# A change to a kernel

A Trainium2 kernel in raw Bass. Each change is traced through the code before it is run; then its result is given, and at the end why.

## The inputs

From the reference program:

~~~python
kernel_name = 'mk_macaron_d1_jaxref_r8_3621d6'
_drawn_inputs = setup_inputs
def setup_inputs(seed: int=0):
    np.random.seed(seed)
    _w = jnp.asarray
    def _L0_attn_setup():
        import jax, jax.numpy as jnp
        import numpy as np
        B, N, DE, H, DH = (2, 128, 128, 16, 64)
        DK = H * DH
        MIN_EXP = -30.0
        EPS = 0.0001
        key = jax.random.key(seed)
        ks = jax.random.split(key, 8)
        def g(i, shape, sc=1.0):
            return jax.random.normal(ks[i], shape, jnp.float32) * sc
        freqs = 10000.0 ** (-np.arange(DH // 2, dtype=np.float64) / (DH // 2))
        omega = jnp.asarray(np.tile(freqs[None, :], (H, 1)), jnp.float32)
        return {'x': g(0, (B, N, DE)), 'Wq': g(1, (DE, 2 * DK), 1.0 / np.sqrt(DE)), 'Wk': g(2, (DE, 2 * DK), 1.0 / np.sqrt(DE)), 'Wv': g(3, (DE, 2 * DK), 1.0 / np.sqrt(DE)), 'Wo': g(4, (2 * DK, DE), 1.0 / np.sqrt(2 * DK)), 'omega': omega, 'mu_raw': g(5, (H,)) - 2.0, 'sigma_raw': g(6, (H,)), 'eta_raw': jnp.ones((H,), jnp.float32), 'gamma_raw': jnp.ones((H,), jnp.float32), 'tau': jnp.ones((H,), jnp.float32), 'nu_raw': jnp.ones((H,), jnp.float32) * 4.0}
    _L0_attn_in = _L0_attn_setup()
    def _L0_ffn_setup():
        import jax, jax.numpy as jnp
        import numpy as np
        B, S, D = (4, 256, 128)
        E, K = (8, 2)
        H = 176
        key = jax.random.key(seed)
        kx, kr, k1, k2, k3 = jax.random.split(key, 5)
        s = 0.02
        return {'x': jax.random.normal(kx, (B, S, D), dtype=jnp.float32), 'w_router': jax.random.normal(kr, (E, D), dtype=jnp.float32) * s, 'w1': jax.random.normal(k1, (E, D, H), dtype=jnp.float32) * s, 'w2': jax.random.normal(k2, (E, H, D), dtype=jnp.float32) * s, 'w3': jax.random.normal(k3, (E, D, H), dtype=jnp.float32) * s}
    _L0_ffn_in = _L0_ffn_setup()
    _d = {'L0_attn_x': _L0_attn_in['x'], 'L0_attn_Wq': _L0_attn_in['Wq'], 'L0_attn_Wk': _L0_attn_in['Wk'], 'L0_attn_Wv': _L0_attn_in['Wv'], 'L0_attn_Wo': _L0_attn_in['Wo'], 'L0_attn_omega': _L0_attn_in['omega'], 'L0_attn_mu_raw': _L0_attn_in['mu_raw'], 'L0_attn_sigma_raw': _L0_attn_in['sigma_raw'], 'L0_attn_eta_raw': _L0_attn_in['eta_raw'], 'L0_attn_gamma_raw': _L0_attn_in['gamma_raw'], 'L0_attn_tau': _L0_attn_in['tau'], 'L0_attn_nu_raw': _L0_attn_in['nu_raw'], 'L0_ffn_w_router': _L0_ffn_in['w_router'], 'L0_ffn_w1': _L0_ffn_in['w1'], 'L0_ffn_w2': _L0_ffn_in['w2'], 'L0_ffn_w3': _L0_ffn_in['w3']}
    _x0 = _d['L0_attn_x']
    _d['L0_attn_x'] = jax.random.normal(jax.random.fold_in(jax.random.key(seed), 1), (8, 512, 128), dtype=_x0.dtype)
    del _x0
    return _d
def setup_inputs(seed=0):
    import zlib
    import numpy as np
    out = dict(_drawn_inputs(seed))
    spreads = {'L0_attn_eta_raw': (1.0, 0.6),
     'L0_attn_gamma_raw': (1.0, 0.6),
     'L0_attn_tau': (1.0, 0.2),
     'L0_attn_nu_raw': (4.0, 0.6)}
    factors = {'L0_ffn_w_router': 8.0, 'L0_ffn_w1': 8.0, 'L0_ffn_w2': 8.0, 'L0_ffn_w3': 8.0}
    for name, (base, spread) in spreads.items():
        noise = np.random.default_rng([zlib.crc32(name.encode()), seed]).standard_normal(out[name].shape)
        drawn = base * np.exp(spread * noise) if base else spread * noise
        out[name] = jnp.asarray(drawn.astype(out[name].dtype))
    for name, factor in factors.items():
        out[name] = (out[name] * factor).astype(out[name].dtype)
    return out
~~~

## The kernel

This version passes the check below. Parts that the changes do not touch are left out, as marked.

~~~python
from contextlib import ExitStack
import numpy as np
import concourse.bass as bass
from concourse import mybir
F32 = mybir.dt.float32
F32R = mybir.dt.float32r
ALU = mybir.AluOpType
ACT = mybir.ActivationFunctionType
AX = mybir.AxisListType
P = 128
D = 128
B, N = 8, 512
TILES = N // P
TT = B * TILES
H, DH = 16, 64
NE, FH = 8, 176
HC = NE * FH // P
# ... lines 18 to 22 left out
HIGHEST = 3.0e38
# ... lines 24 to 28 left out
TWO_PI_HI, TWO_PI_MID = 6.28125, 0.0019350051879882812
TWO_PI_LO = float(2 * np.pi - TWO_PI_HI - TWO_PI_MID)
ROUND_MAGIC = 12582912.0
PI_BELOW = 3.1415925
def wait(eng, sem, value):
    if not (isinstance(value, int) and value <= 0):
        eng.wait_ge(sem, value)
def apart(eng, passed):
    eng.sem_inc(passed, 1)
def mm3(pe, out, lhs, rhs, start, stop):
    pe.matmul(out, lhs[1], rhs[0], start=start, stop=False)
    pe.matmul(out, lhs[0], rhs[1], start=False, stop=False)
    return pe.matmul(out, lhs[0], rhs[0], start=False, stop=stop)
# ... lines 42 to 59 left out
def dense_phase(nc, s, layer):
    first, last_phase = layer == 0, layer == 1
    tag = f"_d{layer}"
    with ExitStack() as ctx:
        sb = lambda name, shape, dt=F32: ctx.enter_context(nc.sbuf_tensor(name + tag, shape, dt))
        sem = lambda name: ctx.enter_context(nc.semaphore(name + tag))
        silu = sb("silu", [P, 2, N])
        gated = sb("gated", [P, 2, N])
        hid = sb("hid", [P, 2, N])
# ... lines 69 to 82 stand in the diff
        y_slot, y_out, y_turned, x_done, stored = (sem(n) for n in (
# ... lines 84 to 93 stand in the diff
            w2_raw = raw[:, 2 * HC * P:3 * HC * P]
            wv_raw = raw[:, 0:H * P].rearrange("p (h k) -> p h k", h=H)
            wo_raw = raw[:, H * P:2 * H * P].rearrange("p (h k) -> p h k", h=H)
            wr_raw = sb("wr_raw", [P, NE])
# ... lines 98 to 100 left out
            wvT = sb("wvT", [P, N])
# ... lines 102 to 104 left out
            angle, cos_t, sin_t, nsin_t = (sb(n, [P, 4, N]) for n in ("angle", "cos_t", "sin_t", "nsin_t"))
            head_sem, wr_in, ident_in, w13_in, w2_in, angle_in, cst_in, wvo_in = (sem(n) for n in (
                "head_sem", "wr_in", "ident_in", "w13_in", "w2_in", "angle_in", "cst_in", "wvo_in"))
            sm_e, sm_ln, wr_hi, wr_lo, w13_hi, w13_lo, w2_hi, w2_lo = (sem(n) for n in (
                "sm_e", "sm_ln", "wr_hi", "wr_lo", "w13_hi", "w13_lo", "w2_hi", "w2_lo"))
            wv_t, wv_sb, wp_mm, wp_hi, wp_lo = (sem(n) for n in ("wv_t", "wv_sb", "wp_mm", "wp_hi", "wp_lo"))
            ang_done, turns_done, wrap_done, abs_done, cos_done, sin_done, trig_out = (sem(n) for n in (
                "ang_done", "turns_done", "wrap_done", "abs_done", "cos_done", "sin_done", "trig_out"))
            stats_raw = sem("stats_raw")
            x_in = [sem(f"x_in{q}") for q in range(4)]
# ... lines 115 to 134 stand in the diff
                    return b
            return None
        def group_of(b):
# ... lines 138 to 145 stand in the diff
            if first:
                x_d = s.x.rearrange("b (i p) d -> p (b i) d", p=P)
                def load_x(q):
                    sp.dma_start(s.x_sb[:, q * 8:(q + 1) * 8, :], x_d[:, q * 8:(q + 1) * 8, :]).then_inc(x_in[q], 16)
# ... lines 150 to 177 left out
            else:
                for c in range(B):
                    sp.wait_ge(x_done, c + 1)
                    sp.dma_start(s.out.rearrange("b (i p) d -> p b i d", p=P)[:, c],
                                 s.x_sb[:, c * TILES:(c + 1) * TILES, :]).then_inc(stored, 16)
                sp.wait_ge(stored, 16 * B)
# ... lines 184 to 218 stand in the diff
                c, k, par = e // HC, e % HC, e % 2
                hid_cols = slice(k * P, (k + 1) * P)
                up_cols = slice((HC + k) * P, (HC + k + 1) * P)
                toks = slice(c * N, (c + 1) * N)
                xT = (s.xT[0][:, toks], s.xT[1][:, toks])
# ... lines 224 to 231 left out
            def down(e):
                c, k, par = e // HC, e % HC, e % 2
                if first and c == 0:
                    pe.wait_ge(w2_lo, 1 + sum(k >= lo for lo, hi in PIECES2[1:]))
# ... lines 236 to 241 stand in the diff
                pe.wait_ge(y_out, c + 1)
                for k in range(TILES):
                    last = pe.transpose(y_bank[c % 2][:, k * P:(k + 1) * P], yT[:, k * P:(k + 1) * P], s.ident[:])
# ... lines 245 to 260 stand in the diff
                pe.wait_ge(ident_in, 16)
            turn_x(0, y_bank[0])
            turn_x(1, y_bank[1])
            if first:
                pe.wait_ge(wr_lo, 1)
            route(0)
# ... lines 267 to 294 stand in the diff
                if e + 2 < SLOTS:
# ... lines 296 to 299 left out
                    turn_y(c - 1)
# ... lines 301 to 308 stand in the diff
                par = e % 2
# ... lines 310 to 312 left out
            def copy_out(c):
                a.wait_ge(y_slot, (c + 1) * HC)
                wait(a, y_turned, c)
# ... lines 316 to 325 stand in the diff
                a.activation(s.xT[0][:, b * N:(b + 1) * N], bank, ACT.Copy).then_inc(xhi_done, 1)
            def exponentials(g):
                n = (GROUPS[g][1] - GROUPS[g][0]) * TILES
                a.wait_ge(gap_done, g + 1)
                a.activation(e_s[:, 0:n], gap[:, 0:n], ACT.Exp).then_inc(exp_done, 1)
            def expand(b):
                a.wait_ge(w_done, group_of(b) + 1)
# ... lines 333 to 342 stand in the diff
                             ACT.Copy).then_inc(w13_hi, 1)
            def down_high(n):
                cols = slice(PIECES2[n][0] * P, PIECES2[n][1] * P)
                a.activation(s.w2s[0][:, cols], w2_raw[:, cols], ACT.Copy).then_inc(w2_hi, 1)
            def angles(g):
# ... lines 348 to 357 stand in the diff
                a.activation(cos_t[:, g], cos_t[:, g], ACT.Sin, bias=half_pi[:], scale=-1.0).then_inc(cos_done, 1)
            nc.scalar.preload_act_table_set("natural_log_exp_and_others")
            if first:
                a.wait_ge(sm_e, 1)
                a.activation(sc[:, 0, 0:H], head_in[:, 0], ACT.Exp, scale=-1.0).then_inc(sm_ln, 1)
                a.activation(sc[:, 2], sc[:, 1], ACT.Exp, scale=-1.0).then_inc(sm_ln, 1)
                a.wait_ge(sm_e, 2)
                a.activation(sc[:, 4], sc[:, 3], ACT.Ln).then_inc(sm_ln, 1)
# ... lines 366 to 375 stand in the diff
                a.wait_ge(w13_in, 32)
# ... lines 377 to 380 left out
            if first:
                a.wait_ge(w2_in, 16)
# ... lines 383 to 390 stand in the diff
                    do_silu(e + 1)
                a.wait_ge(hid_done, e + 1)
                wait(a, y_slot, e - 1)
                a.activation(hid_hi[:, par], hid[:, par], ACT.Copy).then_inc(hi_done, 1)
                if c > 0 and k == COPY:
# ... lines 396 to 455 stand in the diff
                g.wait_ge(w13_hi, n + 1)
                g.tensor_tensor(halves[1], w13_raw[:, :, cols], halves[0].bitcast(F32),
                                ALU.subtract).then_inc(w13_lo, 1)
            def down_low(n):
                cols = slice(PIECES2[n][0] * P, PIECES2[n][1] * P)
# ... lines 461 to 477 stand in the diff
                weights_low(2)
                down_low(0)
                down_low(1)
            for e in range(SLOTS):
                par = e % 2
                g.wait_ge(hi_done, e + 1)
# ... lines 484 to 507 stand in the diff
            def step(ins):
                count[0] += 1
                ins.then_inc(dve, 1)
                v.wait_ge(dve, count[0])
            ts, tt, stt = v.tensor_scalar, v.tensor_tensor, v.scalar_tensor_tensor
# ... lines 513 to 517 left out
            def aggregate(b0, b1):
                v.wait_ge(stats_raw, b1)
                for t in range(b0 * TILES, b1 * TILES):
                    last = v.bn_aggr(s.mv[:, t, :], stats[:, t, :])
# ... lines 522 to 534 stand in the diff
                    t = b * TILES + q
                    last = ts(xn[:, j % 2, q], s.x_sb[:, t, :], s.mv[:, t, 0:1], rstd[:, t:t + 1],
                              ALU.subtract, ALU.mult)
                last.then_inc(xn_dve, 1)
            def low(j, bank):
                b = j % B
                cols = slice(b * N, (b + 1) * N)
                v.wait_ge(xhi_done, j + 1)
                tt(s.xT[1][:, cols], bank, s.xT[0][:, cols].bitcast(F32), ALU.subtract).then_inc(xlo_done, 1)
            wide = lambda x, n: x.unsqueeze(2).broadcast_to([P, n, NE])
            flat = lambda x: x.rearrange("p t e -> p (t e)")
            def size(g):
# ... lines 547 to 584 stand in the diff
                tt(gated[:, par], u_bank[par], silu[:, par], ALU.mult).then_inc(gated_done, 1)
# ... lines 586 to 595 stand in the diff
                tt(xc, y_bank[c % 2].rearrange("p (a b) -> p a b", a=TILES), xc, ALU.add).then_inc(x_done, 1)
            def moments_out(c):
                v.wait_ge(x_done, c + 1)
# ... lines 599 to 601 left out
            def aggregate_out(c):
                aggregate_from = B + c + 1
                v.wait_ge(stats_raw, aggregate_from)
                for t in range(c * TILES, (c + 1) * TILES):
# ... lines 606 to 618 stand in the diff
                raw = head_in[:, 1:5].rearrange("p a h -> p (a h)")
                step(ts(sc[:, 5], raw, -1.0, None, ALU.mult))
                step(tt(sc[:, 1], sc[:, 5], raw, ALU.max))
# ... lines 622 to 668 left out
            if first:
# ... lines 670 to 674 left out
                moments(1)
# ... lines 676 to 699 stand in the diff
            gate(0)
            if first:
                moments(2)
                moments(3)
            for e in range(SLOTS):
                c, k = e // HC, e % HC
                weigh(e)
                if e + 1 < SLOTS:
# ... lines 708 to 753 stand in the diff
                    aggregate_out(c - 1)
                if e == 20:
# ... lines 756 to 798 stand in the diff
        sb = lambda name, shape, dt=F32: ctx.enter_context(nc.sbuf_tensor(name, shape, dt))
        sem = lambda name: ctx.enter_context(nc.semaphore(name))
# ... lines 801 to 807 left out
        wqk = [[sb(f"wqk_{half}{k}", [P, 2 * P], F32R) for half in ("hi", "lo")] for k in range(2)]
# ... lines 809 to 829 left out
        S = {n: sem(n) for n in names.split()}
        trig_in = (S["trig_in0"], S["trig_in1"])
        block = ctx.enter_context(nc.Block())
        both = lambda t: t[:].unsqueeze(1).broadcast_to([P, 2, N])
# ... lines 834 to 920 left out
            def values(i, r):
                b = r % B
                if live(i, r + 1):
                    wait(pe, S["qn_done"], i * 16 + r + 2)
                    wait(pe, S["norm_done"], i * 16 + r + 2)
                wo = tuple(w[:, bass.ds((i * 2 + r // B) * P, 2 * P)] for w in s.wp)
                for J in range(TILES):
                    t = slice((b * TILES + J) * P, (b * TILES + J + 1) * P)
                    last = mm3(pe, s.pV[:, 2 * J * P:2 * (J + 1) * P], (s.xT[0][:, t], s.xT[1][:, t]), wo, True, True)
                last.then_inc(S["v_done"], 1)
# ... lines 931 to 1052 left out
            def spread(i, r):
                n, par = i * 16 + r, parity(r)
                wait(g, S["decay_done"], i * 2 + r // B + 1)
                wait(g, S["norm_done"], n + 1)
                wait(g, S["w_done"], n)
                for I in ORDER:
                    last = g.tensor_tensor(ek[:, span(I)], decay[par][:, span(I)], knorm[:, 0:(I + 1) * P], ALU.mult)
                last.then_inc(S["ek_done"], 1)
# ... lines 1061 to 1105 left out
                v.scalar_tensor_tensor(s.pS[:, 0:SW], s.pS[:, 0:SW], -2.0, ek[:], ALU.mult, ALU.add).then_inc(S["w_done"], 1)
# ... lines 1107 to 1169 left out
def program(nc, args, out):
    with ExitStack() as ctx:
        sb = lambda name, shape, dt=F32: ctx.enter_context(nc.sbuf_tensor(name, shape, dt))
# ... lines 1173 to 1175 left out
        s.x_sb = sb("x_sb", [P, TT, D])
        s.xT = [sb(f"xT_{h}", [P, B * N], F32R) for h in ("hi", "lo")]
# ... lines 1178 to 1184 stand in the diff
        s.ones = sb("ones", [P, P])
        s.dist = sb("dist", [P, SW])
        s.upper = sb("upper", [P, P])
        s.prio = sb("prio", [P, NE])
        s.pS = ps("pS", [P, 3 * N])
        s.pQK = ps("pQK", [P, 2 * N])
        s.pV = ps("pV", [P, 2 * N])
        s.p5, s.p6, s.p7 = s.pV[:, 0:N], s.pV[:, N:2 * N], ps("p7", [P, N])
# ... lines 1193 to 1232 left out
~~~

## The check

Each version is built for the chip and then run in the instruction-level simulator with its race detector on. The run must end, and the outputs must be finite and agree with the reference within bounds. A version can fail by a data race, a semaphore race, a deadlock, NaN or inf, wrong values, a read of memory that it has not written, or a refusal by the build. The simulator fills memory that was never written with NaN and refuses most reads of bytes that still belong to an earlier tile.

## Change 1, to the kernel above

~~~diff
--- before.py
+++ after.py
@@ -69,14 +69,12 @@
         hid_hi = sb("hid_hi", [P, 2, N], F32R)
         hid_lo = sb("hid_lo", [P, 2, N], F32R)
         yT = sb("yT", [P, N])
-        wb = sb("wb", [P, 4, N])
         wexp = sb("wexp", [P, 2, TILES, NE, P // NE])
         xn = sb("xn", [P, 2, TILES, P])
-        var, rstd, tmp = sb("var", [P, TT]), sb("rstd", [P, TT]), sb("tmp", [P, TT])
+        var, root_y, rstd, shift = (sb(n, [P, TT]) for n in ("var", "root_y", "rstd", "shift"))
         GT = 3 * TILES
         sm = sb("sm", [P, 4, GT])
-        gap, e_s, rest = sb("gap", [P, GT, NE]), sb("e_s", [P, GT, NE]), sb("rest", [P, GT, NE])
-        pick = sb("pick", [P, 2, GT, NE])
+        gap, e_s, second = (sb(n, [P, GT, NE]) for n in ("gap", "e_s", "second"))
         w = sb("w", [P, TT, NE])
         guw_done, silu_done, gated_done, hid_done, hi_done, lo_done = (sem(n) for n in (
             "guw_done", "silu_done", "gated_done", "hid_done", "hi_done", "lo_done"))
@@ -84,10 +82,10 @@
             "y_slot", "y_out", "y_turned", "x_done", "stored"))
         var_done, ln_done, root_done, rstd_done, dve = (sem(n) for n in (
             "var_done", "ln_done", "root_done", "rstd_done", "dve"))
-        xn_dve, xn_pool, xt_done, xhi_done, xlo_done = (sem(n) for n in (
-            "xn_dve", "xn_pool", "xt_done", "xhi_done", "xlo_done"))
-        logit_done, gap_done, exp_done, w_done, wexp_dve, wexp_act, wb_done, wb_copied = (sem(n) for n in (
-            "logit_done", "gap_done", "exp_done", "w_done", "wexp_dve", "wexp_act", "wb_done", "wb_copied"))
+        xn_dve, xn_act, xt_done, xhi_done, xlo_done = (sem(n) for n in (
+            "xn_dve", "xn_act", "xt_done", "xhi_done", "xlo_done"))
+        logit_done, gap_done, exp_done, w_done, wexp_dve, wexp_act, wb_done = (sem(n) for n in (
+            "logit_done", "gap_done", "exp_done", "w_done", "wexp_dve", "wexp_act", "wb_done"))
         if first:
             raw = sb("raw", [P, 3 * HC * P])
             w13_raw = raw[:, 0:2 * HC * P].rearrange("p (a c) -> p a c", a=2)
@@ -115,20 +113,29 @@
         g_bank = (s.pS[:, 0:N], s.pQK[:, 0:N])
         u_bank = (s.pS[:, N:2 * N], s.pQK[:, N:2 * N])
         y_bank = (s.p6[:], s.p7[:])
-        route_bank, extra_bank = s.pS[:, 2 * N:3 * N], s.p5[:]
-        logits = route_bank[:, 0:GT * NE].rearrange("p (t e) -> p t e", e=NE)
+        w_bank = (s.p5[:], s.pS[:, 2 * N:3 * N])
         SLOTS = B * HC
         COPY, TURN, ADD, STATS, AGGR = range(1, 6)
         GROUPS = ((0, 2), (2, 5), (5, 8))
-        TURN_AT = {2: 8, 3: 10, 4: 12, 5: 30, 6: 32, 7: 34}
-        ROUTE_AT = (None, 14, 36)
-        EXPAND_AT = {2: 20, 3: 22, 4: 25, 5: 42, 6: 44, 7: 47}
-        SPREAD_AT = {2: 21, 3: 24, 4: 26, 5: 43, 6: 46, 7: 48}
-        EXP_AT = (None, 15, 39)
-        AGAIN_AT = {0: 49, 1: 51, 2: 53, 3: 76, 4: 78, 5: 83} if first else {}
-        VALUE_AT = (16, 26, 55, 62) if first else ()
+        TURN_AT = {2: 6, 3: 8, 4: 10, 5: 38, 6: 40, 7: 42}
+        LOGIT_AT = {2: 12, 3: 12, 4: 13, 5: 45, 6: 45, 7: 46}
+        ROUTE_AT = (None, 13, 46)
+        EXP_AT = (None, 14, 47)
+        EXPAND_AT = {b: (b - 1) * HC + 8 for b in range(2, B)}
+        SPREAD_AT = {b: (b - 1) * HC + 9 for b in range(1, B)}
+        AGAIN_AT = {0: 51, 1: 53, 2: 62, 3: 76, 4: 82, 5: 84} if first else {}
+        VALUE_AT = (24, 34, 56, 67) if first else ()
         PIECES = ((0, 2), (2, 5), (5, HC))
         PIECES2 = ((0, 3), (3, HC))
+        def turn_bank(j, e):
+            return y_bank[(e // HC + 1) % 2]
+        def value_bank(g):
+            return w_bank[(VALUE_AT[g] // HC + 1) % 2]
+        def scratch(g):
+            bank = w_bank[(1, 0, 1)[g]]
+            n = (GROUPS[g][1] - GROUPS[g][0]) * TILES
+            part = lambda lo: bank[:, lo * GT * NE:lo * GT * NE + n * NE].rearrange("p (t e) -> p t e", e=NE)
+            return bank[:, 0:n * 2 * NE].rearrange("p (t a e) -> p t a e", a=2, e=NE), part(2), part(3), part(4)
         def at(table, e):
             for b, slot in table.items():
                 if slot == e:
@@ -138,8 +145,8 @@
             return sum(b >= lo for lo, hi in GROUPS) - 1
         def tiles(b0, b1):
             return slice(b0 * TILES, b1 * TILES)
-        def values_before(e):
-            return sum(slot + 2 < e for slot in VALUE_AT)
+        def turned_before(e):
+            return 2 + sum(slot < e for slot in (*TURN_AT.values(), *AGAIN_AT.values()))
         block = ctx.enter_context(nc.Block())
         @block.sync
         def _(sp):
@@ -184,35 +191,35 @@
         @block.tensor
         def _(pe):
             def turn_x(j, bank):
-                pe.wait_ge(xn_pool, j + 1)
+                pe.wait_ge(xn_act, j + 1)
                 if j < 2:
                     pe.wait_ge(xn_dve, j + 1)
-                elif j < 2 * B - 1:
+                else:
                     pe.wait_ge(xlo_done, j)
-                else:
-                    pe.wait_ge(xn_dve, 3)
-                    pe.wait_ge(wb_copied, B)
                 for q in range(TILES):
                     last = pe.transpose(bank[:, q * P:(q + 1) * P], xn[:, j % 2, q], s.ident[:])
                 last.then_inc(xt_done, 1)
             def route(b):
                 g = group_of(b)
+                both = scratch(g)[0]
                 pe.wait_ge(xlo_done, b + 1)
-                wait(pe, wb_copied, GROUPS[g][0])
+                if g > 0:
+                    pe.wait_ge(hid_done, LOGIT_AT[GROUPS[g][0]] // HC * HC)
                 for q in range(TILES):
                     toks = slice((b * TILES + q) * P, (b * TILES + q + 1) * P)
-                    last = mm3(pe, logits[:, (b - GROUPS[g][0]) * TILES + q], (s.xT[0][:, toks], s.xT[1][:, toks]),
-                               (s.wr[0][:], s.wr[1][:]), True, True)
+                    out = both[:, (b - GROUPS[g][0]) * TILES + q]
+                    pe.matmul(out.rearrange("p a e -> p (a e)"), s.xT[0][:, toks], s.wr[:],
+                              start=True, stop=False)
+                    last = pe.matmul(out[:, 0], s.xT[1][:, toks], s.wr[:, 0:NE], start=False, stop=True)
                 last.then_inc(logit_done, 1)
-            def spread(b, bank):
+            def spread(b):
                 if b == 0:
                     pe.wait_ge(wexp_dve, 1)
                 else:
                     pe.wait_ge(wexp_act, b)
-                if b > 1:
-                    pe.wait_ge(wb_copied, b)
+                    wait(pe, hid_done, (b - 1) * HC)
                 for q in range(TILES):
-                    last = pe.transpose(bank[:, q * P:(q + 1) * P],
+                    last = pe.transpose(w_bank[b % 2][:, q * P:(q + 1) * P],
                                         wexp[:, b % 2, q].rearrange("p e j -> p (e j)"), s.ident[:])
                 last.then_inc(wb_done, 1)
             def products(e):
@@ -236,6 +243,7 @@
                 pe.wait_ge(lo_done, e + 1)
                 if k == 0:
                     wait(pe, x_done, c - 1)
+                    pe.wait_ge(xlo_done, turned_before(e - 1))
                 mm3(pe, y_bank[c % 2], tuple(w[:, k * P:(k + 1) * P] for w in s.w2s),
                     (hid_hi[:, par], hid_lo[:, par]), k == 0, k == HC - 1).then_inc(y_slot, 1)
             def turn_y(c):
@@ -245,16 +253,14 @@
                 last.then_inc(y_turned, 1)
             def value_turn(g):
                 pe.wait_ge(wvo_in, 32)
-                wait(pe, wp_lo, g)
-                pe.wait_ge(xlo_done, 2)
-                pe.wait_ge(wb_copied, 1)
+                pe.wait_ge(hid_done, VALUE_AT[g] // HC * HC)
                 for k in range(4):
-                    last = pe.transpose(extra_bank[:, k * P:(k + 1) * P], wv_raw[:, g * 4 + k], s.ident[:])
+                    last = pe.transpose(value_bank(g)[:, k * P:(k + 1) * P], wv_raw[:, g * 4 + k], s.ident[:])
                 last.then_inc(wv_t, 1)
             def value_product(g):
                 pe.wait_ge(wv_sb, g + 1)
                 for k in range(4):
-                    last = pe.matmul(extra_bank[:, k * P:(k + 1) * P], wvT[:, k * P:(k + 1) * P], wo_raw[:, g * 4 + k],
+                    last = pe.matmul(value_bank(g)[:, k * P:(k + 1) * P], wvT[:, k * P:(k + 1) * P], wo_raw[:, g * 4 + k],
                                      start=True, stop=True)
                 last.then_inc(wp_mm, 1)
             if first:
@@ -267,28 +273,26 @@
             route(1)
             products(0)
             products(1)
-            spread(0, extra_bank)
-            spread(1, route_bank)
+            spread(0)
             for e in range(SLOTS):
                 c, k = e // HC, e % HC
                 b = at(TURN_AT, e)
                 if b is not None:
-                    wait(pe, wb_copied, 1)
-                    if first:
-                        wait(pe, wp_lo, values_before(e))
-                    turn_x(b, extra_bank)
+                    wait(pe, x_done, e // HC)
+                    turn_x(b, turn_bank(b, e))
                 b = at(AGAIN_AT, e)
                 if b is not None:
-                    wait(pe, wp_lo, values_before(e))
-                    turn_x(B + b, extra_bank)
-                b = at(TURN_AT, e - 2)
-                if b is not None:
-                    route(b)
+                    wait(pe, x_done, e // HC)
+                    turn_x(B + b, turn_bank(b, e))
+                for b, slot in LOGIT_AT.items():
+                    if slot == e:
+                        route(b)
                 b = at(SPREAD_AT, e)
                 if b is not None:
-                    spread(b, route_bank)
+                    if b in (GROUPS[1][0] + 1, GROUPS[2][0] + 1):
+                        pe.wait_ge(w_done, group_of(b) + 1)
+                    spread(b)
                 if e in VALUE_AT:
-                    pe.wait_ge(xlo_done, sum(slot < e for slot in (*TURN_AT.values(), *AGAIN_AT.values())) + 2)
                     value_turn(VALUE_AT.index(e))
                 if e - 2 in VALUE_AT:
                     value_product(VALUE_AT.index(e - 2))
@@ -301,8 +305,9 @@
             down(SLOTS - 1)
             turn_y(B - 1)
             if first:
-                turn_x(B + 6, extra_bank)
-                turn_x(B + 7, route_bank)
+                pe.wait_ge(hid_done, SLOTS)
+                turn_x(B + 6, w_bank[0])
+                turn_x(B + 7, w_bank[1])
         @block.scalar
         def _(a):
             def do_silu(e):
@@ -316,10 +321,20 @@
                 a.activation(yT[:], y_bank[c % 2], ACT.Copy, scale=0.5).then_inc(y_out, 1)
             def root(n, b0, b1):
                 a.wait_ge(var_done, n + 1)
-                a.activation(rstd[:, tiles(b0, b1)], var[:, tiles(b0, b1)], ACT.Ln).then_inc(ln_done, 1)
+                a.activation(root_y[:, tiles(b0, b1)], var[:, tiles(b0, b1)], ACT.Ln).then_inc(ln_done, 1)
                 a.wait_ge(ln_done, n + 1)
-                a.activation(rstd[:, tiles(b0, b1)], rstd[:, tiles(b0, b1)], ACT.Exp,
+                a.activation(root_y[:, tiles(b0, b1)], root_y[:, tiles(b0, b1)], ACT.Exp,
                              scale=-0.5).then_inc(root_done, 1)
+            def normalise(j, q0, q1):
+                b = j % B
+                if q0 == 0:
+                    wait(a, xt_done, j - 1)
+                for q in range(q0, q1):
+                    t = b * TILES + q
+                    last = a.activation(xn[:, j % 2, q], s.x_sb[:, t, :], ACT.Identity,
+                                        bias=shift[:, t:t + 1], scale=rstd[:, t:t + 1])
+                if q1 == TILES:
+                    last.then_inc(xn_act, 1)
             def high(j, bank):
                 b = j % B
                 a.wait_ge(xt_done, j + 1)
@@ -333,10 +348,6 @@
                 wait(a, wb_done, b - 1)
                 a.activation(wexp[:, b % 2], w[:, tiles(b, b + 1)].unsqueeze(3).broadcast_to([P, TILES, NE, P // NE]),
                              ACT.Copy).then_inc(wexp_act, 1)
-            def keep_spread(b, bank):
-                a.wait_ge(wb_done, b + 1)
-                wait(a, hid_done, (b - 3) * HC)
-                a.activation(wb[:, b % 4], bank, ACT.Copy).then_inc(wb_copied, 1)
             def weights_high(n):
                 cols = slice(PIECES[n][0] * P, PIECES[n][1] * P)
                 a.activation(s.w13[0][:].rearrange("p (a c) -> p a c", a=2)[:, :, cols], w13_raw[:, :, cols],
@@ -348,10 +359,10 @@
                 a.wait_ge(angle_in, 32)
                 a.activation(angle[:, g], t_row[:], ACT.Identity, scale=omega[:, g:g + 1]).then_inc(ang_done, 1)
             def magnitude(g):
-                a.wait_ge(wrap_done, 4 * (g + 1))
+                a.wait_ge(wrap_done, 6 * (g + 1))
                 a.activation(cos_t[:, g], angle[:, g], ACT.Abs).then_inc(abs_done, 1)
             def sine(g, out, scale):
-                a.wait_ge(wrap_done, 4 * (g + 1))
+                a.wait_ge(wrap_done, 6 * (g + 1))
                 a.activation(out[:, g], angle[:, g], ACT.Sin, scale=scale).then_inc(sin_done, 1)
             def cosine(g):
                 a.wait_ge(abs_done, g + 1)
@@ -366,10 +377,13 @@
                 a.wait_ge(sm_e, 3)
                 a.activation(sc[:, 10, 0:H], sc[:, 8, 3 * H:4 * H], ACT.Ln).then_inc(sm_ln, 1)
                 a.wait_ge(wr_in, 32)
-                a.activation(s.wr[0][:], wr_raw[:], ACT.Copy).then_inc(wr_hi, 1)
+                a.activation(s.wr[:, 0:NE], wr_raw[:], ACT.Copy).then_inc(wr_hi, 1)
                 root(0, 0, 2)
             else:
                 root(0, 0, B)
+            a.wait_ge(rstd_done, 1)
+            normalise(0, TILES // 2, TILES)
+            normalise(1, TILES // 2, TILES)
             high(0, y_bank[0])
             high(1, y_bank[1])
             if first:
@@ -383,8 +397,6 @@
                 for n in range(len(PIECES2)):
                     down_high(n)
             expand(1)
-            keep_spread(0, extra_bank)
-            keep_spread(1, route_bank)
             for e in range(SLOTS):
                 c, k, par = e // HC, e % HC, e % 2
                 if e + 1 < SLOTS:
@@ -396,60 +408,59 @@
                     copy_out(c - 1)
                 b = at(TURN_AT, e)
                 if b is not None:
-                    high(b, extra_bank)
+                    high(b, turn_bank(b, e))
                 b = at(AGAIN_AT, e)
                 if b is not None:
-                    high(B + b, extra_bank)
+                    high(B + b, turn_bank(b, e))
                 b = at(EXPAND_AT, e)
                 if b is not None:
                     expand(b)
-                b = at(SPREAD_AT, e)
-                if b is not None:
-                    keep_spread(b, route_bank)
-                if first and e == 5:
-                    root(1, 2, B)
+                if first and e == 2:
+                    root(1, 2, 5)
                 if e in EXP_AT:
-                    if first and e == EXP_AT[2]:
-                        root(2, 0, 3)
+                    if first:
+                        root(EXP_AT.index(e) + 1, *((5, B), (0, 3))[EXP_AT.index(e) - 1])
                     exponentials(EXP_AT.index(e))
                 if first and e == 72:
-                    root(3, 3, 6)
+                    root(4, 3, 6)
+                for j0, table in ((0, TURN_AT), (B, AGAIN_AT)):
+                    b = at(table, e + 2)
+                    if b is not None:
+                        if first:
+                            a.wait_ge(rstd_done, (2 if b < 5 else 3) if j0 == 0 else 4 + b // 3)
+                        normalise(j0 + b, 0, TILES // 2)
+                    b = at(table, e + 1)
+                    if b is not None:
+                        normalise(j0 + b, TILES // 2, TILES)
                 for g in range(4 if first else 0):
-                    if e == (6, 7, 9, 11)[g]:
+                    if e == (0, 1, 3, 12)[g]:
                         angles(g)
-                    if e == (31, 50, 59, 69)[g]:
+                    if e == (24, 43, 54, 66)[g]:
                         magnitude(g)
-                    if e == (33, 52, 60, 70)[g]:
+                    if e == (27, 44, 55, 70)[g]:
                         sine(g, sin_t, 1.0)
-                    if e == (35, 54, 61, 71)[g]:
+                    if e == (28, 46, 64, 71)[g]:
                         sine(g, nsin_t, -1.0)
-                    if e == (36, 58, 63, 73)[g]:
+                    if e == (29, 48, 65, 73)[g]:
                         cosine(g)
                 if e - 1 in VALUE_AT:
                     a.wait_ge(wv_t, VALUE_AT.index(e - 1) + 1)
                     wait(a, wp_mm, VALUE_AT.index(e - 1))
-                    a.activation(wvT[:], extra_bank, ACT.Copy).then_inc(wv_sb, 1)
+                    a.activation(wvT[:], value_bank(VALUE_AT.index(e - 1)), ACT.Copy).then_inc(wv_sb, 1)
                 if e - 2 in VALUE_AT:
                     g = VALUE_AT.index(e - 2)
                     a.wait_ge(wp_mm, g + 1)
-                    a.activation(s.wp[0][:, g * N:(g + 1) * N], extra_bank, ACT.Copy).then_inc(wp_hi, 1)
+                    a.activation(s.wp[0][:, g * N:(g + 1) * N], value_bank(g), ACT.Copy).then_inc(wp_hi, 1)
             copy_out(B - 1)
             if first:
-                root(4, 6, B)
-                high(B + 6, extra_bank)
-                high(B + 7, route_bank)
+                root(5, 6, B)
+                a.wait_ge(rstd_done, 6)
+                normalise(B + 6, 0, TILES)
+                normalise(B + 7, 0, TILES)
+                high(B + 6, w_bank[0])
+                high(B + 7, w_bank[1])
         @block.gpsimd
         def _(g):
-            def normalise(j, q0, q1):
-                b = j % B
-                if q0 == 0 or j < 2:
-                    wait(g, xt_done, j - 1)
-                for q in range(q0, q1):
-                    t = b * TILES + q
-                    last = g.tensor_scalar(xn[:, j % 2, q], s.x_sb[:, t, :], s.mv[:, t, 0:1], rstd[:, t:t + 1],
-                                           ALU.subtract, ALU.mult)
-                if q1 == TILES:
-                    last.then_inc(xn_pool, 1)
             def weights_low(n):
                 cols = slice(PIECES[n][0] * P, PIECES[n][1] * P)
                 halves = tuple(w[:].rearrange("p (a c) -> p a c", a=2)[:, :, cols] for w in s.w13)
@@ -461,17 +472,6 @@
                 g.wait_ge(w2_hi, n + 1)
                 g.tensor_tensor(s.w2s[1][:, cols], w2_raw[:, cols], s.w2s[0][:, cols].bitcast(F32),
                                 ALU.subtract).then_inc(w2_lo, 1)
-            def turns(n, part):
-                if part == 0:
-                    g.wait_ge(ang_done, n + 1)
-                    g.tensor_scalar(cos_t[:, n], angle[:, n], float(1 / (2 * np.pi)), ROUND_MAGIC,
-                                    ALU.mult, ALU.add).then_inc(turns_done, 1)
-                else:
-                    g.wait_ge(turns_done, 2 * n + 1)
-                    g.tensor_scalar(cos_t[:, n], cos_t[:, n], ROUND_MAGIC, None, ALU.subtract).then_inc(turns_done, 1)
-            g.wait_ge(rstd_done, 1)
-            normalise(0, TILES // 2, TILES)
-            normalise(1, TILES // 2, TILES)
             if first:
                 weights_low(0)
                 weights_low(1)
@@ -484,24 +484,6 @@
                 wait(g, y_slot, e - 1)
                 g.tensor_tensor(hid_lo[:, par], hid[:, par], hid_hi[:, par].bitcast(F32),
                                 ALU.subtract).then_inc(lo_done, 1)
-                for j0, table in ((0, TURN_AT), (B, AGAIN_AT)):
-                    b = at(table, e + 2)
-                    if b is not None:
-                        if first:
-                            g.wait_ge(rstd_done, 2 if j0 == 0 else 3 + b // 3)
-                        normalise(j0 + b, 0, TILES // 2)
-                    b = at(table, e + 1)
-                    if b is not None:
-                        normalise(j0 + b, TILES // 2, TILES)
-                for n in range(4 if first else 0):
-                    if e == (12, 14, 16, 18)[n]:
-                        turns(n, 0)
-                    if e == (13, 15, 17, 19)[n]:
-                        turns(n, 1)
-            if first:
-                g.wait_ge(rstd_done, 5)
-                normalise(B + 6, 0, TILES)
-                normalise(B + 7, TILES // 2, TILES)
         @block.vector
         def _(v):
             count = [0]
@@ -522,13 +504,18 @@
                 step(last)
             def variance(b0, b1):
                 ts(var[:, tiles(b0, b1)], s.mv[:, tiles(b0, b1), 1], LN_EPS, None, ALU.add).then_inc(var_done, 1)
-            def refine(n, b0, b1):
-                y, v_, t = (x[:, tiles(b0, b1)] for x in (rstd, var, tmp))
+            def refine(n, b0, b1, bank):
+                at_ = tiles(b0, b1)
+                size_ = (b1 - b0) * TILES
+                t, mean = bank[:, N - 2 * size_:N - size_], bank[:, N - size_:N]
                 v.wait_ge(root_done, n + 1)
-                step(tt(t, y, y, ALU.mult))
-                step(tt(t, t, v_, ALU.mult))
+                step(v.tensor_copy(t, root_y[:, at_]))
+                step(tt(t, t, root_y[:, at_], ALU.mult))
+                step(tt(t, t, var[:, at_], ALU.mult))
                 step(ts(t, t, -0.5, 1.5, ALU.mult, ALU.add))
-                tt(y, y, t, ALU.mult).then_inc(rstd_done, 1)
+                step(tt(rstd[:, at_], t, root_y[:, at_], ALU.mult))
+                step(ts(mean, s.mv[:, at_, 0], -1.0, None, ALU.mult))
+                tt(shift[:, at_], mean, rstd[:, at_], ALU.mult).then_inc(rstd_done, 1)
             def normalise(j, q0, q1):
                 b = j % B
                 for q in range(q0, q1):
@@ -547,38 +534,44 @@
                 return (GROUPS[g][1] - GROUPS[g][0]) * TILES
             def route_gap(g):
                 n = size(g)
+                both, logits, _, _ = scratch(g)
                 v.wait_ge(logit_done, GROUPS[g][1])
-                step(v.tensor_reduce(sm[:, 0, 0:n], logits[:, 0:n], AX.X, ALU.max))
-                tt(gap[:, 0:n], logits[:, 0:n], wide(sm[:, 0, 0:n], n), ALU.subtract).then_inc(gap_done, 1)
-                v.wait_ge(gap_done, g + 1)
-            def prefer(k, n):
-                step(v.tensor_reduce(sm[:, 1, 0:n], pick[:, k, 0:n], AX.X, ALU.max))
-                step(tt(pick[:, k, 0:n], pick[:, k, 0:n], wide(sm[:, 1, 0:n], n), ALU.is_equal))
+                step(v.tensor_copy(second[:, 0:n], both[:, :, 1]))
+                step(tt(logits, both[:, :, 0], second[:, 0:n], ALU.add))
+                step(v.tensor_reduce(sm[:, 0, 0:n], logits, AX.X, ALU.max))
+                tt(gap[:, 0:n], logits, wide(sm[:, 0, 0:n], n), ALU.subtract).then_inc(gap_done, 1)
             def prio(n):
                 return s.prio[:].unsqueeze(1).broadcast_to([P, n, NE])
-            def route_best(g):
+            def prefer(pick, k, n, out):
+                step(tt(pick, pick, prio(n), ALU.mult))
+                step(v.tensor_reduce(sm[:, k, 0:n], pick, AX.X, ALU.max))
+                step(tt(out, pick, wide(sm[:, k, 0:n], n), ALU.is_equal))
+            def route_first(g):
                 n = size(g)
-                step(stt(pick[:, 0, 0:n], gap[:, 0:n], 0.0, prio(n), ALU.is_equal, ALU.mult))
+                _, logits, pick, _ = scratch(g)
+                step(tt(pick, logits, wide(sm[:, 0, 0:n], n), ALU.is_equal))
             def route_rest(g):
                 n = size(g)
-                step(stt(flat(rest[:, 0:n]), flat(pick[:, 0, 0:n]), -HIGHEST, flat(gap[:, 0:n]), ALU.mult, ALU.add))
+                _, _, pick, rest = scratch(g)
+                v.wait_ge(gap_done, g + 1)
+                step(stt(rest, pick, -HIGHEST, gap[:, 0:n], ALU.mult, ALU.add))
             def route_second(g):
                 n = size(g)
-                step(v.tensor_reduce(sm[:, 0, 0:n], rest[:, 0:n], AX.X, ALU.max))
-                step(tt(pick[:, 1, 0:n], rest[:, 0:n], wide(sm[:, 0, 0:n], n), ALU.is_equal))
-                step(tt(pick[:, 1, 0:n], pick[:, 1, 0:n], prio(n), ALU.mult))
+                _, _, _, rest = scratch(g)
+                step(v.tensor_reduce(sm[:, 0, 0:n], rest, AX.X, ALU.max))
+                step(tt(rest, rest, wide(sm[:, 0, 0:n], n), ALU.is_equal))
             def route_both(g):
                 n = size(g)
-                step(tt(pick[:, 0, 0:n], pick[:, 0, 0:n], pick[:, 1, 0:n], ALU.add))
-            def route_sum(g):
-                n = size(g)
-                v.wait_ge(exp_done, g + 1)
-                step(v.tensor_reduce(sm[:, 2, 0:n], e_s[:, 0:n], AX.X, ALU.add))
-                step(v.reciprocal(sm[:, 3, 0:n], sm[:, 2, 0:n]))
+                _, _, pick, rest = scratch(g)
+                step(tt(pick, pick, second[:, 0:n], ALU.add))
             def route_weights(g):
                 n = size(g)
-                step(tt(e_s[:, 0:n], e_s[:, 0:n], wide(sm[:, 3, 0:n], n), ALU.mult))
-                tt(w[:, tiles(*GROUPS[g])], e_s[:, 0:n], pick[:, 0, 0:n], ALU.mult).then_inc(w_done, 1)
+                _, _, pick, _ = scratch(g)
+                v.wait_ge(exp_done, g + 1)
+                step(v.tensor_reduce(sm[:, 1, 0:n], e_s[:, 0:n], AX.X, ALU.add))
+                step(v.reciprocal(sm[:, 2, 0:n], sm[:, 1, 0:n]))
+                step(tt(pick, pick, wide(sm[:, 2, 0:n], n), ALU.mult))
+                tt(w[:, tiles(*GROUPS[g])], pick, e_s[:, 0:n], ALU.mult).then_inc(w_done, 1)
             def gate(e):
                 par = e % 2
                 v.wait_ge(silu_done, e + 1)
@@ -586,10 +579,10 @@
             def weigh(e):
                 c, k, par = e // HC, e % HC, e % 2
                 if k == 0:
-                    v.wait_ge(wb_copied, c + 1)
+                    v.wait_ge(wb_done, c + 1)
                 v.wait_ge(gated_done, e + 1)
                 wait(v, lo_done, e - 1)
-                tt(hid[:, par], wb[:, c % 4], gated[:, par], ALU.mult).then_inc(hid_done, 1)
+                tt(hid[:, par], w_bank[c % 2], gated[:, par], ALU.mult).then_inc(hid_done, 1)
             def add_out(c):
                 v.wait_ge(y_turned, c + 1)
                 xc = s.x_sb[:, c * TILES:(c + 1) * TILES, :]
@@ -606,13 +599,18 @@
                     last = v.bn_aggr(s.mv[:, t, :], stats[:, t, :])
                 step(last)
             def wrap(g, part):
-                v.wait_ge(turns_done, 2 * g + 2)
-                wait(v, wrap_done, 4 * g + part)
-                if part < 3:
-                    sizes = (TWO_PI_HI, TWO_PI_MID, TWO_PI_LO)
-                    stt(angle[:, g], cos_t[:, g], -sizes[part], angle[:, g], ALU.mult, ALU.add).then_inc(wrap_done, 1)
+                wait(v, wrap_done, 6 * g + part)
+                if part == 0:
+                    v.wait_ge(ang_done, g + 1)
+                    op = ts(cos_t[:, g], angle[:, g], float(1 / (2 * np.pi)), ROUND_MAGIC, ALU.mult, ALU.add)
+                elif part == 1:
+                    op = ts(cos_t[:, g], cos_t[:, g], ROUND_MAGIC, None, ALU.subtract)
+                elif part < 5:
+                    size_ = (TWO_PI_HI, TWO_PI_MID, TWO_PI_LO)[part - 2]
+                    op = stt(angle[:, g], cos_t[:, g], -size_, angle[:, g], ALU.mult, ALU.add)
                 else:
-                    ts(angle[:, g], angle[:, g], PI_BELOW, -PI_BELOW, ALU.min, ALU.max).then_inc(wrap_done, 1)
+                    op = ts(angle[:, g], angle[:, g], PI_BELOW, -PI_BELOW, ALU.min, ALU.max)
+                op.then_inc(wrap_done, 1)
             q = lambda k, j: sc[:, k, j * H:(j + 1) * H]
             par_ = lambda k: s.params[:, :, k]
             def softplus():
@@ -676,24 +674,23 @@
                 aggregate(0, 2)
                 variance(0, 2)
                 v.wait_ge(wr_hi, 1)
-                tt(s.wr[1][:], wr_raw[:], s.wr[0][:].bitcast(F32), ALU.subtract).then_inc(wr_lo, 1)
-                refine(0, 0, 2)
+                tt(s.wr[:, NE:2 * NE], wr_raw[:], s.wr[:, 0:NE].bitcast(F32), ALU.subtract).then_inc(wr_lo, 1)
+                refine(0, 0, 2, w_bank[0])
             else:
                 variance(0, B)
-                refine(0, 0, B)
+                refine(0, 0, B, w_bank[0])
             v.wait_ge(rstd_done, 1)
             normalise(0, 0, TILES // 2)
             normalise(1, 0, TILES // 2)
             low(0, y_bank[0])
             low(1, y_bank[1])
             route_gap(0)
-            route_best(0)
-            prefer(0, size(0))
+            route_first(0)
+            prefer(scratch(0)[2], 1, size(0), scratch(0)[2])
             route_rest(0)
             route_second(0)
-            prefer(1, size(0))
+            prefer(scratch(0)[3], 2, size(0), second[:, 0:size(0)])
             route_both(0)
-            route_sum(0)
             route_weights(0)
             v.wait_ge(w_done, 1)
             v.tensor_copy(wexp[:, 0], w[:, tiles(0, 1)].unsqueeze(3).broadcast_to([P, TILES, NE, P // NE])).then_inc(wexp_dve, 1)
@@ -708,46 +705,48 @@
                     gate(e + 1)
                 if c > 0 and k == ADD:
                     add_out(c - 1)
+                b = at(TURN_AT, e - 1)
+                if b is not None:
+                    low(b, turn_bank(b, e - 1))
+                b = at(AGAIN_AT, e - 1)
+                if b is not None:
+                    low(B + b, turn_bank(b, e - 1))
                 for g in (1, 2):
                     if e == ROUTE_AT[g]:
                         route_gap(g)
                     if e == ROUTE_AT[g] + 1:
-                        route_best(g)
+                        route_first(g)
                     if e == ROUTE_AT[g] + 2:
-                        prefer(0, size(g))
+                        prefer(scratch(g)[2], 1, size(g), scratch(g)[2])
                     if e == ROUTE_AT[g] + 3:
                         route_rest(g)
                         route_second(g)
                     if e == ROUTE_AT[g] + 4:
-                        prefer(1, size(g))
+                        prefer(scratch(g)[3], 2, size(g), second[:, 0:size(g)])
                         route_both(g)
-                        route_sum(g)
                     if e == ROUTE_AT[g] + 5:
                         route_weights(g)
-                b = at(TURN_AT, e - 1)
-                if b is not None:
-                    low(b, extra_bank)
-                b = at(AGAIN_AT, e - 1)
-                if b is not None:
-                    low(B + b, extra_bank)
                 if not first:
                     continue
                 if e == 0:
                     aggregate(2, 4)
                     moments(4)
                 if e == 1:
+                    aggregate(4, 5)
+                    variance(2, 5)
+                if e == 3:
+                    refine(1, 2, 5, w_bank[1])
+                if e == 4:
                     moments(5)
-                if e == 2:
-                    aggregate(4, 6)
-                if e == 3:
+                if e == 5:
                     moments(6)
-                if e == 4:
+                if e == 8:
                     moments(7)
-                if e == 5:
-                    aggregate(6, B)
-                    variance(2, B)
-                if e == 6:
-                    refine(1, 2, B)
+                if e == 10:
+                    aggregate(5, B)
+                    variance(5, B)
+                if e == 19:
+                    refine(2, 5, B, w_bank[0])
                 if c > 1 and k == STATS:
                     moments_out(c - 1)
                 if c > 1 and k == AGGR:
@@ -756,43 +755,41 @@
                     moments_out(0)
                 if e == 21:
                     aggregate_out(0)
-                if e == 38:
+                if e == 39:
                     variance(0, 3)
-                if e == 46:
-                    refine(2, 0, 3)
-                if e == 72:
+                if e == 48:
+                    refine(3, 0, 3, w_bank[1])
+                if e == 71:
                     variance(3, 6)
                 if e == 73:
-                    refine(3, 3, 6)
+                    refine(4, 3, 6, w_bank[1])
                 for g in range(4):
-                    if e == (22, 29, 61, 65)[g]:
+                    if e == (28, 40, 61, 72)[g]:
                         cols = slice(g * N, (g + 1) * N)
                         v.wait_ge(wp_hi, g + 1)
-                        tt(s.wp[1][:, cols], extra_bank, s.wp[0][:, cols].bitcast(F32), ALU.subtract).then_inc(wp_lo, 1)
-                    for part in range(4):
-                        if e == ((23, 24, 28, 30), (32, 34, 42, 43), (44, 45, 51, 53), (64, 66, 67, 68))[g][part]:
+                        tt(s.wp[1][:, cols], value_bank(g), s.wp[0][:, cols].bitcast(F32), ALU.subtract).then_inc(wp_lo, 1)
+                    for part in range(6):
+                        if e == ((2, 6, 12, 19, 22, 23), (24, 29, 30, 31, 32, 33), (34, 35, 42, 44, 45, 53),
+                                 (55, 56, 57, 63, 64, 65))[g][part]:
                             wrap(g, part)
-                if e == 55:
+                if e == 66:
                     params_mu()
-                if e == 56:
+                if e == 67:
                     params_a()
-                if e == 57:
+                if e == 68:
                     params_nu()
-                if e == 62:
+                if e == 74:
                     params_coef()
-                if e == 63:
+                if e == 75:
                     params_lam()
             add_out(B - 1)
             if first:
                 moments_out(B - 1)
                 aggregate_out(B - 1)
                 variance(6, B)
-                refine(4, 6, B)
-                v.wait_ge(rstd_done, 5)
-                wait(v, xt_done, B + 6)
-                normalise(B + 7, 0, TILES // 2)
-                low(B + 6, extra_bank)
-                low(B + 7, route_bank)
+                refine(5, 6, B, y_bank[0])
+                low(B + 6, w_bank[0])
+                low(B + 7, w_bank[1])
 def attention_phase(nc, s):
     PAIRS = H * B
     with ExitStack() as ctx:
@@ -1178,7 +1175,7 @@
         s.mv = sb("mv", [P, TT, 2])
         s.w13 = [sb(f"w13_{h}", [P, 2 * HC * P], F32R) for h in ("hi", "lo")]
         s.w2s = [sb(f"w2_{h}", [P, HC * P], F32R) for h in ("hi", "lo")]
-        s.wr = [sb(f"wr_{h}", [P, NE], F32R) for h in ("hi", "lo")]
+        s.wr = sb("wr", [P, 2 * NE], F32R)
         s.wp = [sb(f"wp_{h}", [P, H * P], F32R) for h in ("hi", "lo")]
         s.params = sb("params", [P, H, NPAR])
         s.ident = sb("ident", [P, P])
~~~

### Trace

Step 1. Hunks in order.
- Buffers: `wb`, `tmp`, `rest` and `pick` go; `root_y`, `shift` and `second` come.
- Semaphores: `xn_pool` becomes `xn_act`; `wb_copied` goes.
- Banks and tables: `w_bank = (p5, pS third)`; `turn_bank`, `value_bank` and `scratch` share `y_bank` and `w_bank`; slot tables change; `turned_before` replaces `values_before`.
- TensorE: `turn_x`, `route` (16 columns, then 8), `spread`, a new wait in `down`, value banks, loop order.
- ScalarE: `root` into `root_y`, `normalise` moved here, `keep_spread` gone, waits of `6 * (g + 1)`.
- GpSimd: `normalise` and `turns` gone.
- VectorE: `refine` uses a PSUM corner and writes `shift`; routing works in PSUM; `weigh` reads PSUM; `wrap` has six parts; slots move.
- `program`: `s.wr` is one `[P, 16]` tensor.

Step 2. Sizes. `HC` = 8·176/128 = 11, `SLOTS` = 88, `GT*NE` = 96. The scratch parts start at columns 192, 288 and 384 and end by 480; the logit pairs take at most 192. `refine` with 12 tiles takes 488..511, so the two never overlap. All fit in one 512-column bank.

Step 3. Are the new VectorE operands legal? The Trainium skill's PSUM page says that a VectorE instruction takes at most one tensor input from PSUM. `tt(logits, both[:, :, 0], second...)`, `stt(rest, pick, ..., gap)`, `tt(pick, pick, second)`, `tt(t, t, root_y)` and `tt(hid, w_bank, gated)` each have one PSUM and one SBUF input. The writes there are fp32. This closes.

Step 4. Does `route` lose its accumulation? For each q, a starting matmul of 16 columns is followed at once by `out[:, 0]` with `start=False`. The next q's start clears the bank's bits but not its data, and nothing adds to the earlier columns again. The values survive.

Step 5. Startup and deadlock. `root(0)` precedes ScalarE's `wait_ge(rstd_done, 1)`, and `refine(0)` needs only that root. `var_done` 2 comes at VectorE e=1, root 1 at ScalarE e=2, refine 1 at e=3, and `normalise(2)` at ScalarE e=4 waits for `rstd_done` 2. Group 1: `low(4)` at e=11, `route(4)` at 13, `route_gap(1)` at 13, exponentials at 14, weights at 18, `expand(2)` at 19. `wrap` for g=0 ends at e=23 and `magnitude(0)` is at 24. No cycle appears.

Step 6. `w_bank` between `weigh` and `spread`. `spread(b)` waits for `hid_done` (b-1)·11; for b=2 that is 11, so `weigh(10)`, the last read of bank 0 for c=0, is over. `weigh(22)` waits for `wb_done` 3. This pair is ordered by `wait(pe, hid_done, (b - 1) * HC)`.

Step 7. `y_bank` between turns and `down`. `TURN_AT[4]` = 10, so `turn_bank(4, 10)` = `y_bank[(0 + 1) % 2]` = bank 1. `high(4)` reads it at ScalarE e=10. VectorE runs `low(b, turn_bank(b, e - 1))` for it at e=11. `down(11)` has c=1, k=0 and writes `y_bank[1]` with start set. Which wait protects it? `pe.wait_ge(xlo_done, turned_before(e - 1))` gives `turned_before(10)` = 2 + count of slots below 10. Slots 6 and 8 count, 10 does not, so the value is 4. `low(4)` makes `xlo_done` 5.

Step 8. Does another chain order `low(4)` before `down(11)`? `down(11)` waits for `lo_done` 12, which comes from `hi_done` 12, which comes from `hid_done` 12, the increment of `weigh(11)`. In VectorE's iteration 11 the order is `weigh(11)`, `gate(12)`, then `low(4)`, so the increment is made before the read. `x_done` is waited for at 0. `route(4)` waits for `xlo_done` 5 but is at PE iteration 13. `down(SLOTS - 1)` after the loop implies `down(e - 1)` inside it, so `down(11)` sits at iteration 12; that call line itself is left out. `products`' waits are partly left out; the bank reuse they need is `gate(12)` for `products(14)`, still ahead of `low(4)`. Nothing printed orders the VectorE read of `y_bank[1]` against the matmul write.

Step 9. The same edge recurs: `AGAIN_AT[3]` = 76 uses `y_bank[1]` in c=6, and `down(77)` waits for `turned_before(76)`, which excludes slot 76. The slots 42, 53 and 62 are counted properly at e = 44, 55 and 66.

Step 10. `refine` corners in `w_bank`. `refine(2, 5, B, w_bank[0])` is at VectorE e=19, after `weigh(19)` and `gate(20)`. `spread(2)` at PE iteration 20 writes all of `w_bank[0]`. It waits for `wexp_act` 2 (from `w_done` 2, VectorE e=18) and `hid_done` 11. By then the queue has passed `down(18)`, which reaches back to `weigh(18)` only. No printed wait covers the refine. Columns 488..511 are thus a second unordered pair. `refine(4, ..., w_bank[1])` at e=73 against `spread(7)` at 75 reaches back to `weigh(73)`, which precedes that refine, so it is open too. `refine(1)` at e=3 against `spread(1)` at 9 is closed by `down(7)`, which follows `weigh(7)`.

Step 11. Value banks. `VALUE_AT` 34 uses bank 0, and its low half is at e=40; `spread(4)` at 42 follows `turn_x(7)`, whose `xlo_done` 7 comes from `low(6)` at e=41, after that read. For 24, 56 and 67 the read at 28, 61 and 72 is covered by `down` calls before 31, 64 and 75. These close.

Step 12. Weighing. The arithmetic and startup hold up, and no wait cycle was found. The fault met first in program order is `low(4)` reading `y_bank[1]` while `down(11)` may overwrite it, missing an ordering on every schedule; the `refine(2)`/`spread(2)` pair follows. A race detector should report unordered accesses to a PSUM bank. Timing may often put the read first, so wrong values are less likely as the first sign.

Verdict before the run: it fails with a data race (chance of passing: 7 in 100).

### Result

The version failed with a data race.

~~~text
PsumBankConflict: PSUM bank conflict (core 0): PE WRITE(p7) and the earlier DVE READ(p7) both use PSUM bank 7, partitions 0-31, and nothing orders them: the earlier instruction is DVE instruction #155 and engine PE is only synchronized with DVE instructions through #154.
Prior Instruction I-2831 : DVE TensorTensor wait:S[xhi_done_d0]>=5 out=[dt.float32r@xT_lo_set+2048:[[4096, 128], [1, 512]]] in=[dt.float32@p7_set:[[512, 128], [1, 512]], dt.float32@xT_hi_set+2048:[[4096, 128], [1, 512]]] op=AluOpType.subtract  update:S[xlo_done_d0]++1
Current Instruction I-347 :  PE Matmult wait:S[xlo_done_d0]>=4 out=[dt.float32@p7_set:[[512, 128], [1, 512]]] in=[dt.float32r@hid_hi_d0_set+512:[[1024, 128], [1, 512]], dt.float32r@w2_lo_set:[[1408, 128], [1, 128]]] start_tensor_calc=True stop_tensor_calc=False tile_size=(128, 128) tile_position=(0, 0) 
~~~

## Trying a fix

Step 7 found this: DVE's `low(4)` read of `p7`, whose increment makes `xlo_done` 5, meets `down(11)`, which waits for only 4. `turned_before(e)` supplies 5, and cures slot 76 too. Step 10's `refine(2)` against `spread(2)` also needs a wait, `rstd_done` 3.

~~~diff
--- before.py
+++ after.py
@@ -219,4 +219,6 @@
                     pe.wait_ge(wexp_act, b)
                     wait(pe, hid_done, (b - 1) * HC)
+                    if first and b == 2:
+                        pe.wait_ge(rstd_done, 3)
                 for q in range(TILES):
                     last = pe.transpose(w_bank[b % 2][:, q * P:(q + 1) * P],
@@ -244,5 +246,5 @@
                 if k == 0:
                     wait(pe, x_done, c - 1)
-                    pe.wait_ge(xlo_done, turned_before(e - 1))
+                    pe.wait_ge(xlo_done, turned_before(e))
                 mm3(pe, y_bank[c % 2], tuple(w[:, k * P:(k + 1) * P] for w in s.w2s),
                     (hid_hi[:, par], hid_lo[:, par]), k == 0, k == HC - 1).then_inc(y_slot, 1)
~~~

`down(11)` now waits for `xlo_done` 5 and `down(77)` counts slot 76; neither `low` depends on the matmul it holds back. `refine(2)` needs only the root at ScalarE e=14, so `spread(2)` adds no cycle. For `spread(7)`, `expand(7)` follows `hid_done` 75, hence `weigh(74)`, hence `refine(4)`. A hidden fault may remain in the left-out lines, in the 16-column accumulation or in the numerics, but passing is more likely. Chance of passing: 72 in 100.

The patched version failed with a data race.

~~~text
RaceCondition: Single-core race (core 0)
WRITE(pS) without proper synchronization with prior op READ(pS) which is DVE instruction #432, but this WRITE is only synchronized with DVE instructions through #431.
Prior Instruction I-3425 : DVE TensorTensor wait:S[wp_hi_d0]>=4 out=[dt.float32r@wp_lo_set+1536:[[2048, 128], [1, 512]]] in=[dt.float32@pS_set+1024:[[1536, 128], [1, 512]], dt.float32@wp_hi_set+1536:[[2048, 128], [1, 512]]] op=AluOpType.subtract  update:S[wp_lo_d0]++1
Current Instruction I-3432 : DVE TensorCopy wait:S[root_done_d0]>=5 out=[dt.float32@pS_set+1512:[[1536, 128], [1, 12]]] in=[dt.float32@root_y_d0_set+12:[[32, 128], [1, 12]]]  update:S[dve_d0]++1
~~~

### A second try, on top of the first

The first fault no longer shows; the run reached another that it hid, so the patch fell short there. Instruction #432 is the `wp_lo` subtract at VectorE e=72, which reads all 512 columns of `value_bank(3)`, that is `w_bank[1]`, `pS+1024`. The current instruction is the first copy of `refine(4, 3, 6, w_bank[1])` at e=73, which writes columns 488..499, `pS+1512`. Between them `weigh(73)` waits for `gated_done` 74, made by `gate(73)` before #432, and `root_done` 5 follows `var_done` 5 from e=71. So VectorE never sees #432 finished. The change brought it in by giving `refine` this bank corner. VectorE must wait for `wp_lo` 4. The refines at e=19 and 48 follow full-bank reads with `weigh(19)` and `weigh(48)` waiting for `gate(19)` and `gate(48)` between; `refine(5)` follows `low(13)`, at e=85, with `weigh(87)` waiting for `gate(87)` between.

~~~diff
--- before.py
+++ after.py
@@ -765,4 +765,5 @@
                     variance(3, 6)
                 if e == 73:
+                    v.wait_ge(wp_lo, 4)
                     refine(4, 3, 6, w_bank[1])
                 for g in range(4):
~~~

The fourth `wp_lo` increment is #432's own, issued a slot earlier, so the wait must be met and orders the read before the write. It adds no cycle and no uncounted increment, since four are all there are. `spread(7)`, `down(77)` and the last turns come later and trace as ordered. What remains is risk in the untested second dense phase, in left-out lines and in the output values. Chance of passing: 77 in 100.

The patched version passed the check.

The run confirms the three waits together; no run tested `rstd_done` 3 alone, and the patched version was not run on a chip. They order the pairs that the traces found and keep the whole change.

## Why change 1 failed

The Trainium skill's PSUM page gives the first rule: two engines on one bank and quadrant must be ordered. Before the change `low(4)` read `extra_bank`, which `down` never writes. By that page overlapping accesses would raise `PSUM_COLLISION`, and colliding reads mostly return wrong data; whether they would overlap on a chip is not run.

The second rule is the race detector's: between two VectorE compute instructions, issue order does not show that the earlier one's read has finished. No run shows that a chip would go wrong at that pair without the `wp_lo` wait. Before the change `refine` wrote only SBUF, so it had no bank to share.

The trace in hindsight. The trace forecast the failure rightly. Steps 7 and 8 decided it; the result settles step 8's doubt about the partly unseen `products` waits and `down` call.

Step 2 is false: "`refine` with 12 tiles takes 488..511, so the two never overlap". `refine(0, 0, B, w_bank[0])` in the second layer has 32 tiles and takes 448..511, which shares columns 448..479 with the last scratch part of group 1, also in `w_bank[0]`. No race follows: VectorE waits for `rstd_done` 1 right after that refine, and VectorE uses group 1's scratch only from e=13 on.

Step 10 is false where it says that `refine(4)` against `spread(7)` "is open too": ScalarE waits for `hid_done` 75 before `expand(7)`, and `weigh(74)` follows `refine(4)`, so `wexp_act` 7 already orders `spread(7)`.

Step 11 checked the value reads only against the later spreads. It did not set the read at e=72 against the refine of the next slot in the same bank, and that was the second race.

To carry over. When a scratch use moves into a PSUM bank that another engine will write, count the guard's semaphore value at the boundary trip and check that it includes the read issued in the very last slot before the bank changes owner. Check the scratch writes against earlier reads by their own engine too.
